# A change to a kernel

A Trainium2 kernel in raw Bass. Each change is traced through the code before it is run; then its result is given, and at the end why.

## The inputs

From the reference program:

~~~python
kernel_name = 'mk_vit_tower_postln_d2_tok_img768_r4_195dc9'
~~~

The reference program's inputs, by name, type and shape:

~~~text
x: float32 [8, 3, 128, 128]
L0_tok_w_patch: float32 [768, 192]
L0_tok_b_patch: float32 [192]
L0_tok_g1: float32 [192]
L0_tok_beta1: float32 [192]
L0_tok_w_qkv: float32 [192, 2304]
L0_tok_w_out: float32 [768, 192]
L0_tok_b_out: float32 [192]
L0_tok_g2: float32 [192]
L0_tok_beta2: float32 [192]
L0_tok_w_ff1: float32 [192, 768]
L0_tok_b_ff1: float32 [768]
L0_tok_w_ff2: float32 [768, 192]
L0_tok_b_ff2: float32 [192]
L0_attn_wq: float32 [4, 192, 192]
L0_attn_wk: float32 [4, 192, 192]
L0_attn_wv: float32 [4, 192, 192]
L0_attn_wo: float32 [4, 192, 192]
L0_attn_w_gate: float32 [192, 768]
L0_attn_w_up: float32 [192, 768]
L0_ffn_v_w: float32 [192]
L0_ffn_v_b: float32 []
L0_ffn_gate_w: float32 [192, 8]
L0_ffn_gate_b: float32 [8]
L0_ffn_w1: float32 [8, 192, 768]
L0_ffn_b1: float32 [8, 768]
L0_ffn_w2: float32 [8, 768, 192]
L0_ffn_b2: float32 [8, 192]
L0_ffn_out_w: float32 [2, 192]
L0_ffn_out_b: float32 [192]
L0_ffn_bk_scale: float32 [192]
L1_attn_log_slope: float32 [12]
L1_attn_Wq: float32 [192, 192]
L1_attn_Wk: float32 [192, 192]
L1_attn_Wv: float32 [192, 192]
L1_attn_Wo: float32 [192, 192]
L1_attn_Wg1: float32 [192, 16]
L1_attn_Wg2: float32 [16, 192]
L1_attn_ln_w: float32 [192]
L1_attn_ln_b: float32 [192]
L1_ffn_moe0_W1: float32 [192, 768]
L1_ffn_moe0_b1: float32 [768]
L1_ffn_moe0_W2: float32 [768, 192]
L1_ffn_moe0_b2: float32 [192]
L1_ffn_A1_W: float32 [5, 192, 768]
L1_ffn_A1_b: float32 [5, 768]
L1_ffn_A2_W: float32 [5, 768, 192]
L1_ffn_A2_b: float32 [5, 192]
L1_ffn_G_W: float32 [6, 192, 2]
L1_ffn_mids: int32 [64]
~~~

## The kernel

This version passes the check below. Parts that the changes do not touch are left out, as marked.

~~~python
from contextlib import ExitStack
import numpy as np
import concourse.bass as bass
from concourse import mybir
F32 = mybir.dt.float32
I32 = mybir.dt.int32
F32R = mybir.dt.float32r
ALU = mybir.AluOpType
ACT = mybir.ActivationFunctionType
AX = mybir.AxisListType
P = 128
B, C, IMG, PATCH = 8, 3, 128, 16
GRID = IMG // PATCH
S = GRID * GRID
T = B * S
NT = T // P
# ... lines 17 to 20 left out
PAIRS = H // 2
DH0 = 64
DH = D // H
MLP = 768
NF = MLP // P
EA = 4
EM = 8
# ... lines 28 to 36 left out
TURNS = ((1, 0), (1, 1), (2, None), (3, None), (4, 0), (4, 1), (5, 0), (5, 1), (6, 0), (6, 1))
def nth(n, g=None):
    return TURNS.index((n, g)) + 1
# ... lines 40 to 46 stand in the diff
    return lane(e) if j else 5
def vit_tower(nc, a, out):
    ctx = ExitStack()
    with ctx:
        def sb(name, shape, dt=F32):
            return ctx.enter_context(nc.sbuf_tensor(name, shape, dt))
# ... lines 53 to 56 left out
            def take(*dims, rows=P):
                n = int(np.prod(dims))
                v = region[0:rows, at[0]:at[0] + n]
                at[0] += n
                assert at[0] <= region.shape[1], at[0]
                names = ["a", "b", "c", "d", "e"][:len(dims)]
                if len(dims) > 1:
                    v = v.rearrange(f"p ({' '.join(names)}) -> p {' '.join(names)}", **dict(zip(names, dims)))
                return v
            return take
        ps = ctx.enter_context(nc.psum_tensor("ps", [P, 8, 512], F32))
# ... lines 68 to 70 left out
        xT = sb("xT", [P, 2, T])
        rowc = sb("rowc", [P, P])
        colc = sb("colc", [P, P])
        bn = sb("bn", [P, NT, 6])
# ... lines 75 to 81 stand in the diff
        pair_i = sb("pair_i", [P, 1], I32)
        pair = sb("pair", [P, 2])
        bc = {n: sb("bc_" + n, [P, D]) for n in
# ... lines 85 to 89 left out
        decay = sb("decay", [P, 8, S])
# ... lines 91 to 96 left out
        take = carve(front)
# ... lines 98 to 110 left out
        take = carve(front[:, 9600:])
# ... lines 112 to 116 left out
        take = carve(front)
        kb = take(2, B, 2, S), take(2, B // 2, 2, S)
        vz = take(2, NT, PAIRS, 2, 2 * DH)
        qm = take(2, B, 2, S), take(2, B // 2, 2, S)
        gsb = carve(front[:, 2 * 3 * B // 2 * 2 * S * 2 + 2 * NT * PAIRS * 4 * DH:])(NT, D)
# ... lines 122 to 127 stand in the diff
        takew = carve(wide)
        raw = takew(2, EA, 4, D)
        rawg = takew(2, 2, MLP)
        takew = carve(wide)
        NSLOT = 3
# ... lines 133 to 149 left out
        xs = Split(halves[:, xs_at:xs_at + 4 * T], T, True)
        w1x = [Split(halves[:, w_at[k]:w_at[k] + 3 * MLP], MLP) for k in (1, 0)]
# ... lines 152 to 159 left out
        take = carve(front[:, last_at:])
# ... lines 161 to 164 left out
        take = carve(front)
# ... lines 166 to 169 left out
        take = carve(halves_f)
        hs = take(2, NF, 2, T)
# ... lines 172 to 174 left out
        hraw = [turned[:, k * T:(k + 1) * T] for k in range(3)] + [
            front[:, raw_at + k * T:raw_at + (k + 1) * T] for k in range(3)]
        take = carve(turned[:, xs_at + 4 * T:])
# ... lines 178 to 181 left out
        take = carve(turned[:, w_at[0]:w_at[0] + 3 * MLP])
# ... lines 183 to 186 left out
        take = carve(turned)
# ... lines 188 to 192 left out
        take = carve(small)
        gw = take(2, EM)
        gwc = take(2, NCLS, 2)
        vw = take(2, 1)
        vb = take(1)
        lg = take(NT, EM)
# ... lines 199 to 204 left out
        combT = take(T)
# ... lines 206 to 220 left out
        vrow, vrev, frow = line[0:1, 0, :], line[0:1, 1, :], line[0:3, 2, :]
        take = carve(line[0:16, 3:5, :].rearrange("p a b -> p (a b)"))
        chA = take(S, rows=16)
        alt = take(S, rows=16)
        chr_ = take(4, rows=16)
        chB = take(S, 2, rows=16)
        chS = take(S, 2, rows=16)
        chE = take(S, 2, rows=8)
        chG = take(2, S, rows=8)
        chQ = take(2, S, rows=8)
        chF = take(2, S, rows=8)
        names = """wpatch_in rows_in bcast_in wout_in ff_in raw_in rawg_in small_in
# ... lines 233 to 236 left out
            wt_mm wt_act wt_dve
            var_ready rstd_ready ln_done
# ... lines 239 to 246 stand in the diff
            e3_mm e3_done pv3_mm og_done decay_exp decay_done dist_ready wos_made zw_mm
            xg_done cl_mm cl_sub cl_exp selm_done hc_mm hc_done hct_mm hct_done yc_mm yc_done cls_mm
# ... lines 249 to 253 left out
        w1_in = [sem(f"w1_in{i}") for i in range(NSLOT)]
        w2_in = [sem(f"w2_in{i}") for i in range(NSLOT)]
        def col(i):
            return colc[:, i:i + 1]
        def two(bank):
            return ps[:, bank:bank + 2, 0:2 * D]
# ... lines 260 to 263 left out
        tok2, xn2 = pairs_of(tok[:, :, :]), pairs_of(xn[:, :, :])
# ... lines 265 to 281 left out
        def _(sp):
            def load(dst, src, name):
                sp.dma_start(dst, src).then_inc(s[name], 16)
            for c in range(C):
                sp.dma_start(xr[:, c, :], a["x"][:, c].rearrange("b (hh r) w -> hh b (r w)", r=8)).then_inc(x_in[c], 16)
# ... lines 287 to 299 left out
            for g in range(2):
                w = heads_of(a["w_qkv"], 3, g)
                for dst, rows, m in ((wqkv[:, 0], slice(0, P), 3), (wqkv[0:DB, 1], slice(P, D), 3),
                                     (wqkv[DB:P, 1, 0:(2 + g) * H * DH0], slice(P, D), 2 + g)):
                    sp.dma_start(heads_of(dst, m, g), w[rows, 0:m]).then_inc(wqkv_in[g], 16)
# ... lines 305 to 329 left out
            sp.wait_ge(s["consts_made"], 1)
# ... lines 331 to 333 left out
            sp.wait_ge(s["mixer_left"], 1)
# ... lines 335 to 344 left out
            load(wg2[DB:DB + 16], a["Wg2"], "s3_in")
            sp.wait_ge(s["wt_mm"], EA)
# ... lines 347 to 352 stand in the diff
                    sp.dma_start(w1s[at, k, min(r0, 1)], a["w1"][e, r0:r0 + n]).then_inc(w1_in[k], 16)
# ... lines 354 to 359 stand in the diff
                for c, (r0, n) in enumerate(CH):
                    load(a1w[0:n, x, c], a["a1w"][x, r0:r0 + n], "a_in")
            sp.wait_ge(s["y_half"], 2)
            for x in range(5):
                load(a2w[:, x], a["a2w"][x].rearrange("(f p) n -> p f n", p=P), "a_in")
            sp.wait_ge(s["pad_made"], 6)
            load(a1w[DB:DB + 1, :, 1, :], a["a1b"].rearrange("(o e) f -> o e f", o=1), "a_in")
            for b in range(B):
                if b % 4 < 2:
                    sp.wait_ge(s["fin_ready"], b // 2 + 1 + (b >= B // 2))
                    send(sp, b)
            sp.wait_ge(s["fin_ready"], 5)
            send(sp, B - 1)
            sp.wait_ge(s["out_done"], 16 * (2 * B + 3))
        @block.gpsimd
        def _(pool):
            steps = [0]
            def link(ins):
                steps[0] += 1
                ins.then_inc(s["pool_step"], 1)
                pool.wait_ge(s["pool_step"], steps[0])
            told = {}
            def tell(ins, name):
                told[name] = told.get(name, 0) + 1
                ins.then_inc(s[name], 1)
                pool.wait_ge(s[name], told[name])
            link(pool.memset(ident[:, :], 0.0))
            tell(pool.affine_select(out=ident[:, :], in_=ident[:, :], compare_op=ALU.not_equal, fill=1.0, base=0,
                                    pattern=[[-1, P]], channel_multiplier=1), "ident_made")
# ... lines 389 to 393 left out
            for h in range(2):
                r = slice(64 * h, 64 * h + 64)
                link(pool.affine_select(out=causal[r], in_=causal[r], compare_op=ALU.is_ge, fill=NEG, base=0,
                                        pattern=[[-1, S]], channel_multiplier=1))
# ... lines 398 to 400 left out
            link(pool.affine_select(out=lower, in_=lower, compare_op=ALU.is_gt, fill=0.0, base=0,
                                    pattern=[[1, EM], [-1, EM]], channel_multiplier=0))
# ... lines 403 to 445 left out
            tell(pool.memset(wT[1][DB:P, 1, :], 0.0), "pad_made")
            norm()
            add_bias("b_ff2", 2)
            pool.wait_ge(s["h_mm"], NF)
# ... lines 450 to 487 stand in the diff
            tell(pool.memset(vbd3, 0.0), "zeros_made")
            pool.wait_ge(s["y_mm"], EM - 1)
            tell(pool.memset(a1w[DB:P, :, 1, :], 0.0), "pad_made")
            norm()
            pool.wait_ge(s["xB_mm"], nth(5, 1))
# ... lines 493 to 496 left out
            pool.wait_ge(s["y_half"], 2)
# ... lines 498 to 504 left out
        def _(act):
# ... lines 506 to 508 left out
            def weights_high(w, raw_w):
                act.activation(w.high, raw_w[:, 0, 0:w.high.shape[1]], ACT.Copy).then_inc(s["wx_hiA"], 1)
                act.activation(w.both, raw_w[:, 1, 0:w.high.shape[1]], ACT.Copy).then_inc(s["wx_hi"], 1)
            def heads_high(g):
# ... lines 513 to 517 left out
                if g == 1:
                    act.activation(wvx.high, heads_of(wqkv[:, 0], 3, g)[:, 2], ACT.Copy)
                    act.activation(wvx.both, heads_of(wqkv[:, 1], 3, g)[:, 2], ACT.Copy).then_inc(s["wv_hi"], 1)
# ... lines 521 to 599 left out
            def hidden(dst, bias0, func, tiles=range(NF)):
                for f in tiles:
                    bank = jobs[0] % 4
                    jobs[0] += 1
# ... lines 604 to 610 stand in the diff
            turned_weights(3)
            def split_by(mask, x, n):
# ... lines 613 to 616 left out
            def qk_out(e, x):
                act.wait_ge(s["qk1_mm"], 3 * e + (1 - x if e == 1 and x < 2 else x) + 1)
                k = e % 2
                if x == 0:
                    ins = split_by(parity, qm[0][:, k], ps[:, lane(e), :])
                elif x == 1:
                    ins = split_by(pair, kb[0][:, k], ps[:, 5, :])
                else:
                    ins = split_by(parity, qm[1][:, k], ps[:, lane(e), 0:4 * S])
                if x == 2 and e >= 1:
                    ins = split_by(pair, kb[1][:, k], ps[:, lane(e), 4 * S:8 * S])
                ins.then_inc(s["qk1_done"], 1)
            def v_out(e, j):
                act.wait_ge(s["v1_mm"], 2 * e + j + 1)
                if j == 0 and e >= 2:
                    act.wait_ge(s["pv1_mm"], NT * (e - 1))
                own = vz[:, e % 2, 2 * j:2 * j + 2].rearrange("p t a h c -> p (t a) (h c)").rearrange(
                    "p x (g d) -> p x g d", d=DH)[:, :, 0:4:3, :]
                act.activation(own, ps[:, v_bank(e, j), 0:2 * D].rearrange("p (x h d) -> p x h d", h=2, d=DH),
                               ACT.Copy).then_inc(s["v1_done"], 1)
            def fT_out(e):
                act.wait_ge(s["wo1_mm"], 2 * e + 1)
                act.activation(fT[:, e, 0, :], ps[:, 2 if e < EA - 1 else 6, :], ACT.Copy).then_inc(s["fT_top"], 1)
                if e < EA - 1:
                    act.wait_ge(s["wo1_mm"], 2 * e + 2)
                    r = slice(DB * (e % 2), DB * (e % 2) + DB)
                    act.activation(fT[r, e // 2 * 2, 1, :], ps[r, 5, :], ACT.Copy).then_inc(s["fT_end"], 1)
            def oT_out(n):
                e, t = divmod(n, NT)
                act.wait_ge(s["pv1_mm"], n + 1)
# ... lines 647 to 651 left out
            def exp1(n):
                act.wait_ge(s["sub1"], n + 1)
                act.activation(p1[:, n % 3], p1[:, n % 3], ACT.Exp, scale=DH ** -0.5).then_inc(s["exp1"], 1)
            def pT1_out(n):
                act.wait_ge(s["t1_mm"], n + 1)
                if n >= 2:
                    act.wait_ge(s["pv1_mm"], n - 1)
                act.activation(pT1[:, n % 2].rearrange("p (a b) c -> p a (b c)", a=2), ps[:, 0:2, 0:3 * P],
                               ACT.Copy).then_inc(s["pT1_done"], 1)
            def fade_out(p):
# ... lines 662 to 664 left out
                if p == PAIRS - 1:
                    ins.then_inc(s["decay_exp"], 1)
            def w1_high(e):
                act.wait_ge(w1_in[e % NSLOT], 48 * (e // NSLOT + 1))
                if e >= 2:
                    act.wait_ge(s["h_mm"], NF * e)
                act.activation(w1x[e % 2].high, w1s[:, e % NSLOT, 0], ACT.Copy)
                act.activation(w1x[e % 2].both, w1s[:, e % NSLOT, 1], ACT.Copy).then_inc(s["w1_hi"], 1)
# ... lines 673 to 677 left out
            v_out(0, 1)
            qk_out(1, 1)
            qk_out(1, 0)
            exp1(1)
# ... lines 682 to 706 stand in the diff
                    w1_high(t - 2)
            fT_out(EA - 1)
            for i in range(NT):
                act.wait_ge(s["gu_mm"], i + 1)
# ... lines 711 to 717 stand in the diff
                    act.wait_ge(s["y_mm"], e - 1)
                act.activation(w2x[:, e % 2, :, 0:D], w2s[:, e % NSLOT], ACT.Copy).then_inc(s["w2_hi"], 1)
            def expert_hidden(e, f):
                bank = jobs[0] % 4
                jobs[0] += 1
                act.wait_ge(s["h_mm"], jobs[0])
                if e >= 1:
                    act.wait_ge(s["h_lo"], NF * (e - 1) + f + 1)
                act.activation(hraw[f], ps[:, bank, :], ACT.Gelu_apprx_tanh,
                               bias=col(R_MOE + NF * e + f)).then_inc(s["h_act"], 1)
            def hidden_high(e, f):
                act.wait_ge(s["h_act"], NF * (e + 1) + f + 1)
                if e >= 2 and f == 0:
# ... lines 731 to 754 stand in the diff
                act.wait_ge(s["v3_mm"], j + 1)
                for h in range(2):
                    r = slice(64 * h, 64 * h + 64)
# ... lines 758 to 769 left out
            act.activation(q3[:, 0, :], ps[:, 0, :], ACT.Silu).then_inc(s["q3_done"], 1)
            act.wait_ge(s["q3_mm"], 2)
            keys(0, P, 1).then_inc(s["q3_done"], 1)
            act.wait_ge(s["q3_mm"], 3)
            act.activation(q3[0:DB, 1, :], ps[0:DB, 2, :], ACT.Silu).then_inc(s["q3_done"], 1)
# ... lines 775 to 781 stand in the diff
            for k in range(2):
                act.wait_ge(s["hc_mm"], k + 1)
                if k == 0:
                    ins = act.activation(hc[:, 0:T], ps[:, 6, :], ACT.Gelu)
# ... lines 786 to 791 left out
            act.activation(cls_l, cls_l, ACT.Exp).then_inc(s["cl_exp"], 1)
# ... lines 793 to 802 left out
        def _(dve):
            steps = [0]
            def link(ins):
                steps[0] += 1
                ins.then_inc(s["dve_step"], 1)
                dve.wait_ge(s["dve_step"], steps[0])
# ... lines 809 to 816 left out
            def weights_low(w, raw_w, n):
# ... lines 818 to 821 left out
                dve.tensor_tensor(w.both[DB:P], raw_w[DB:P, 1, 0:k], w.both[DB:P].bitcast(F32),
                                  ALU.subtract).then_inc(s["wx_lo"], 1)
# ... lines 824 to 931 left out
            for hp in range(PAIRS):
# ... lines 933 to 939 left out
                if hp == 0:
# ... lines 941 to 943 left out
                    dve.tensor_tensor(wvx.both[DB:P], heads_of(wqkv[DB:P, 1], 3, 1)[:, 2],
                                      wvx.both[DB:P].bitcast(F32), ALU.subtract).then_inc(s["wv_lo"], 1)
            toks = [0]
            def residual(branch, g):
                toks[0] += 1
                dve.wait_ge(s["tok_mm"], toks[0])
                dve.tensor_tensor(tok[:, 2 * g:2 * g + 2, :], tok[:, 2 * g:2 * g + 2, :], branch,
                                  ALU.add).then_inc(s["tok_done"], 1)
# ... lines 952 to 972 left out
            residual(two_tiles(7), 1)
            dve.wait_ge(s["xB_mm"], nth(3))
# ... lines 975 to 985 stand in the diff
                                      ps[:, 3 + half, 0:4 * S].rearrange("p (m a j) -> p m a j", m=2, a=2), mask, ALU.add)
# ... lines 987 to 992 stand in the diff
                                  ALU.subtract).then_inc(s["sub1"], 1)
            def softmax1_out(n):
# ... lines 995 to 1004 stand in the diff
                w = w1x[e % 2]
                dve.tensor_tensor(w.low, w1s[:, e % NSLOT, 0], w.high.bitcast(F32), ALU.subtract)
                dve.tensor_tensor(w.both[DB:P], w1s[DB:P, e % NSLOT, 1], w.both[DB:P].bitcast(F32),
                                  ALU.subtract).then_inc(s["w1_lo"], 1)
# ... lines 1009 to 1012 left out
            dve.wait_ge(s["qk1_mm"], 3)
            for y in range(2):
                ins = dve.tensor_scalar(kb[1][:, 0, :, y, :],
                                        ps[:, 7, 4 * S:8 * S].rearrange("p (b j) -> p b j", j=S),
# ... lines 1017 to 1029 stand in the diff
            def gated(g):
                for i in (2 * g, 2 * g + 1):
                    dve.wait_ge(s["silu_done"], i + 1)
                    ins = dve.tensor_tensor(gsb[:, i, :], gsb[:, i, :], ps[:, GU_BANK[i], D:2 * D], ALU.mult)
# ... lines 1034 to 1046 left out
            part_low(nth(4, 1), 1, xs, 5)
            def w2_low(e):
                dve.wait_ge(s["w2_hi"], e + 1)
# ... lines 1050 to 1063 stand in the diff
            link(dve.tensor_tensor(pr, lg, lmx.unsqueeze(2).to_broadcast([P, NT, EM]), ALU.mult))
            for i in range(NT):
                mine = pr[:, i, :].unsqueeze(2).to_broadcast([P, EM, EM])
                other = pr[:, i, :].unsqueeze(1).to_broadcast([P, EM, EM])
# ... lines 1068 to 1076 left out
            link(dve.tensor_reduce(lmx, comb, AX.X, ALU.add))
            link(dve.reciprocal(lmx, lmx))
            dve.tensor_tensor(comb, comb, lmx.unsqueeze(2).to_broadcast([P, NT, EM]),
# ... lines 1080 to 1101 stand in the diff
                dve.wait_ge(s["chE_in"], 16)
                dve.tensor_tensor(chG[:, 0, :], chS[0:8, :, 0], chE[:, ::-1, 0], ALU.add)
                link(dve.tensor_tensor(chG[:, 1, :], chS[0:8, :, 1], chE[:, ::-1, 1], ALU.add))
                dve.tensor_tensor(chG[:, 0, :], chG[:, 0, :], chA[0:8], ALU.subtract)
                link(dve.tensor_scalar(chG[:, 1, :], chG[:, 1, :], 1.0, None, ALU.add))
                link(dve.tensor_tensor(chQ, chG, chG, ALU.mult))
                link(dve.tensor_tensor(chQ[:, 0, :], chQ[:, 0, :], chQ[:, 1, :], ALU.add))
                link(dve.reciprocal(chQ[:, 1, :], chQ[:, 0, :]))
# ... lines 1110 to 1129 stand in the diff
                link(ins)
                for i in range(NT):
# ... lines 1132 to 1164 stand in the diff
            for c in range(2):
                link(dve.bn_stats(bn[:, c, :], wvo3[:, 1, c, :]))
# ... lines 1167 to 1171 left out
            for g in range(2):
                dve.wait_ge(s["y_half"], g + 1)
# ... lines 1174 to 1189 left out
            dve.wait_ge(s["decay_done"], 1)
# ... lines 1191 to 1262 left out
            for j in range(2):
                last = ps[:, 7, 2 * P + 96 * j:2 * P + 96 * j + 96].rearrange("p (g n) -> p g n", g=3)[:, :, 0:3 * B]
# ... lines 1265 to 1308 left out
        def _(pe):
            def mm(o, l, r, start, stop):
                return pe.matmul(o, l, r, start=start, stop=stop)
# ... lines 1312 to 1375 left out
            def turn_part(x, g, normed, banks):
# ... lines 1377 to 1379 left out
                for pair in ([0, 1], [2, 3]) if g is None else (tiles_of(g),):
                    last = g is not None or pair[0] == 2
# ... lines 1382 to 1549 left out
            def up_high(w, x, g, turn):
                pe.wait_ge(s["part_hiA"], parted(turn))
                for f in range(4):
                    at = jobs[0] + f
                    if g == 0:
                        pe.wait_ge(s["h_act"], at - 3)
                    high_half(ps[:, at % 4, half(g)], w, slice(f * P, (f + 1) * P), x, g)
            def up_rest(w, x, g, turn):
                pe.wait_ge(s["part_hi"], parted(turn))
                for f in range(4):
                    both_half(ps[:, (jobs[0] + f) % 4, half(g)], w, slice(f * P, (f + 1) * P), x, g)
                pe.wait_ge(s["part_lo"], parted(turn))
                for f in range(4):
                    ins = low_half(ps[:, (jobs[0] + f) % 4, half(g)], w, slice(f * P, (f + 1) * P), x, g)
                    if g == 1:
                        ins.then_inc(s["h_mm"], 1)
                if g == 1:
                    jobs[0] += 4
# ... lines 1568 to 1607 left out
            def project1(e, x):
                if x == 1 and e == 0:
                    pe.wait_ge(s["wt_act"], EA)
                    pe.wait_ge(s["wt_dve"], EA)
                    pe.nop().then_inc(s["mixer_left"], 1)
                if x == 1 and e == 1:
                    pe.wait_ge(s["v1_done"], 1)
                if x == 0 and e >= 1:
                    pe.wait_ge(s["v1_done"], 2 * e)
                if x == 2:
                    pe.wait_ge(s["qk1_done"], 3 * e + (2 if e == 1 else 1))
                if x < 2:
                    for k in range(2):
                        ins = mm(ps[:, 5 if x else lane(e), :], wT[e][:, k, x * P:(x + 1) * P], xT[:, k, :], k == 0, k == 1)
                else:
                    for m in range(2):
                        at = 2 * P + DB * m
                        for k in range(2):
                            for y in range(2):
                                ins = mm(ps[DB * y:DB * y + DB, 7 if e == 0 and m else lane(e), 4 * S * m:4 * S * (m + 1)],
                                         wT[e][:, k, at:at + DB],
                                         xT[:, k, :].rearrange("p (b n) -> p b n", n=S)[:, y:B:2, :], k == 0, k == 1)
                ins.then_inc(s["qk1_mm"], 1)
            def values_in(e, j):
                pe.wait_ge(s["qk1_done"], 3 * e + 2 + j)
                if e >= 2:
                    pe.wait_ge(s[("fT_end", "fT_top")[j]], e - 1)
                for m in range(2):
                    i = 2 * j + m
                    for k in range(2):
                        ins = mm(ps[:, v_bank(e, j), m * D:m * D + D], xT[:, k, i * P:(i + 1) * P],
                                 wT[e][:, k, 2 * D:3 * D], k == 0, k == 1)
                ins.then_inc(s["v1_mm"], 1)
            def scores1(n):
                e, t = divmod(n, NT)
                if t == 0:
                    pe.wait_ge(s["qk1_done"], 3 * e + 3)
                    if e == 0:
                        pe.wait_ge(s["k1_first"], 1)
                if n >= 1:
                    pe.wait_ge(s["s1_read"], n)
                for c, m in ((0, 0), (0, 1), (1, 0)):
                    for half in range(2):
                        r = slice(DB * half, DB * half + DB)
                        b, at = t if c else 2 * t + m, (2 * c + m) * P
                        ins = mm(ps[:, 3 + half, at:at + P], qm[c][r, e % 2, b].rearrange("p h i -> p (h i)"),
                                 kb[c][r, e % 2, b].rearrange("p a j -> p (a j)"), True, True)
                ins.then_inc(s["s1_mm"], 1)
            def turn1(n):
                pe.wait_ge(s["p1_done"], n + 1)
                if n >= 1:
                    pe.wait_ge(s["pT1_done"], n)
                for p in range(PAIRS):
                    ins = tr(ps[:, p // 3, (p % 3) * P:(p % 3 + 1) * P], p1[:, n % 3, p].rearrange("p m j -> p (m j)"))
                ins.then_inc(s["t1_mm"], 1)
            def values1(n):
                e, t = divmod(n, NT)
                pe.wait_ge(s["pT1_done"], n + 1)
                pe.wait_ge(s["v1_done"], 2 if n == 0 else 2 * e + 1 + t // 2)
# ... lines 1667 to 1676 left out
                ins.then_inc(s["pv1_mm"], 1)
            def join(e, c):
                last = e == EA - 1
                if c == 0:
                    pe.wait_ge(s["oT1_done"], NT * (e + 1))
                if not last:
                    if e + 2 < EA:
                        pe.wait_ge(s["qk1_done"], 3 * (e + 2) + 3)
                    else:
                        pe.wait_ge(s["v1_done"], 2 * EA)
                r0, n = CH[c]
                at = DB * (e % 2) if c else 0
                bank = (6, 0)[c] if last else (2, 5)[c]
                for h in range(2):
                    ins = mm(ps[at:at + n, bank, :], woT[e][0:96, h, r0:r0 + n], oT1[0:96, e % 2, h, :], h == 0, h == 1)
                ins.then_inc(s["wo1_mm"], 1)
# ... lines 1693 to 1698 left out
            first = ((0, 0), (1, 0), (2, 0), (0, 1))
            for x in range(3):
# ... lines 1701 to 1708 stand in the diff
            for n in range(N1):
                e, t = divmod(n, NT)
# ... lines 1711 to 1731 stand in the diff
                    gate_up(t + 1, first)
                else:
                    pe.wait_ge(s["s1_read"], N1)
# ... lines 1735 to 1739 left out
            pe.wait_ge(s["fT_top"], EA)
            gate_up(0, ((3, 0),))
            gate_up(1, ((3, 0),))
            pe.wait_ge(s["fT_end"], EA)
# ... lines 1744 to 1749 left out
            keep_busy(2, 0)
            def gates():
# ... lines 1752 to 1761 stand in the diff
            def down_split(e, tiles):
                w, h = w2x[:, e % 2], hs[:, (e + 1) % 2]
# ... lines 1764 to 1769 stand in the diff
            for e in range(EM):
                pe.wait_ge(s["w1_lo"], e + 1)
                if e == 0:
                    up_high(w1x[0], xs, 0, nth(4, 0))
# ... lines 1774 to 1784 stand in the diff
                else:
                    up(w1x[e % 2], xs, range(2))
                    pe.wait_ge(s["y_done"], e - 1)
                    for i in range(NT):
                        ins = tr(ps[0:EM, 7, i * P:(i + 1) * P], comb[:, i, :])
                    ins.then_inc(s["combT_mm"], 1)
                    up(w1x[e % 2], xs, range(2, 4))
                    pe.wait_ge(s["combT_done"], 1)
                    pe.wait_ge(s["chF_in"], 32)
                    for i in range(NT):
                        mm(two_t(4, i), combT[0:EM, i * P:(i + 1) * P], b2m[0:EM], True, False)
                        ins = mm(two_t(4, i), frow[:, i * P:(i + 1) * P], ow3[0:3], False, True)
                    ins.then_inc(s["extra_mm"], 1)
                    up(w1x[e % 2], xs, range(4, NF))
# ... lines 1799 to 1810 stand in the diff
            turn_part(xn, 0, 4, (2, 5))
            keep_busy(3, 3)
# ... lines 1813 to 1831 left out
            half_product(ps[0:DB + 16, 3, half(1)], w3x, tail3, xs, 1, turn=nth(5, 1)).then_inc(s["gate1_mm"], 1)
            half_product(ps[:, 0, half(1)], w3x, q3_at, xs, 1).then_inc(s["q3_mm"], 1)
            half_product(ps[:, 1, half(1)], w3x, k3_at, xs, 1).then_inc(s["q3_mm"], 1)
            split_product(ps[0:DB, 2, :], w3x, slice(2 * P, 2 * P + DB), xs).then_inc(s["q3_mm"], 1)
# ... lines 1836 to 1961 left out
~~~

## The check

Each version is built for the chip and then run in the instruction-level simulator with its race detector on. The run must end, and the outputs must be finite and agree with the reference within bounds. A version can fail by a data race, a semaphore race, a deadlock, NaN or inf, wrong values, a read of memory that it has not written, or a refusal by the build. The simulator fills memory that was never written with NaN and refuses most reads of bytes that still belong to an earlier tile. The race detector takes semaphore waits and drains, with what follows from them, as order. Queue order serves between TensorE's matmuls and transposes, except in the row-tile case below; on another engine it does not order a compute instruction's write after an earlier compute instruction's read, whatever the distance. It also counts as data races, when nothing orders them, two engines on one PSUM bank and 32-partition quadrant, reads included; two matmuls from different row tiles of one tiling mode into one bank and quadrant; and two Pool instructions in which different Q7 cores both read or both write the same 16 partitions, the cores being counted from each operand's start partition. A wait on an engine's compute instruction covers its earlier compute instructions. Most reads of SBUF or PSUM bytes last written under another tensor's name are refused, padding included.

## Change 1, to the kernel above

~~~diff
--- before.py
+++ after.py
@@ -40,7 +40,6 @@
 def parted(k):
     return sum(n != 3 for n, _ in TURNS[:k])
 GU_BANK = (3, 4, 5, 2)
-CH_DVE, CH_ALL = 3, 9
 def lane(e):
     return 6 if e == 0 else 2
 def v_bank(e, j):
@@ -75,7 +74,7 @@
         mv = sb("mv", [P, NT, 2])
         rstd = sb("rstd", [P, NT])
         neghalf = sb("neghalf", [P, NT])
-        spare = sb("spare", [P, 2])
+        spare = sb("spare", [P, 1])
         causal = sb("causal", [P, S])
         par_i = sb("par_i", [P, 1], I32)
         parity = sb("parity", [P, 2])
@@ -122,6 +121,7 @@
         p1 = take(3, PAIRS, 2, S)
         pT1 = take(2, PAIRS, P)
         mx1 = take(2, 2 * PAIRS)
+        sum1 = take(2, 2 * PAIRS)
         oT1 = take(2, 2, T)
         fT = take(EA, 2, T)
         last_at = 19600
@@ -239,8 +239,8 @@
             q0_mm k0_mm v0_mm q0_done k0_done v0_done s0_mm sub0 exp0 p0_done t0_mm pT0_done
             pv0_mm oT0_done zeros_made
             tok_mm tok_done bias_added
-            mixer_left h_mm h_act h_hi h_lo w2_hi w2_lo chain_dve chain_pool y_mm y_half y_done
-            qk1_mm qk1_done v1_mm v1_done s1_mm s1_read sub1 exp1 t1_mm pT1_done pv1_mm p1_done
+            mixer_left h_mm h_act h_hi h_lo w2_hi w2_lo y_mm y_half y_done
+            qk1_mm qk1_done v1_mm v1_done s1_mm s1_read sub1 exp1 t1_mm pT1_done pv1_mm sum1_done p1_done
             oT1_done wo1_mm fT_top fT_end gu_mm silu_done
             lg_mm lg_sub lg_exp comb_done combT_mm combT_done v_mm chain_in feat_out extra_mm extra_done
             gate1_mm gate1_done gate3_mm gate3_done gate3_out q3_mm q3_done v3_mm v3_done
@@ -347,6 +347,10 @@
             load(m0w2, a["m0w2"].rearrange("(f p) n -> p f n", p=P), "m0_in")
             for e in range(EM):
                 k = e % NSLOT
+                if e == NSLOT:
+                    sp.wait_ge(s["chain_in"], 1)
+                    sp.dma_start(chA[0:8], vrow.rearrange("o (b n) -> o b n", n=S)).then_inc(s["rowmv_in"], 16)
+                    sp.dma_start(chA[8:16], vrev.rearrange("o (b n) -> o b n", n=S)).then_inc(s["rowmv_in"], 16)
                 if e >= NSLOT:
                     sp.wait_ge(s["w1_lo"], e - NSLOT + 1)
                 for r0, n, at in ((0, P, slice(0, P)), (P, DB, slice(0, DB)), (P, DB, slice(DB, P))):
@@ -354,6 +358,11 @@
                 if e >= NSLOT:
                     sp.wait_ge(s["w2_lo"], e - NSLOT + 1)
                 sp.dma_start(w2s[:, k], a["w2"][e].rearrange("(f p) n -> p f n", p=P)).then_inc(w2_in[k], 16)
+            sp.wait_ge(s["chain_in"], 2)
+            sp.dma_start(chE, chS[8:16]).then_inc(s["chE_in"], 16)
+            sp.wait_ge(s["feat_out"], 1)
+            for k in range(2):
+                sp.dma_start(frow[k:k + 1].rearrange("o (b n) -> o b n", n=S), chF[:, k, :]).then_inc(s["chF_in"], 16)
             sp.wait_ge(s["y_mm"], EM - 1)
             sp.wait_ge(s["h_lo"], NF * EM)
             for x in range(5):
@@ -450,38 +459,30 @@
             link(pool.memset(wT[2][DB:P, 1, :], 0.0))
             tell(pool.memset(wT[3][DB:P, 1, :], 0.0), "pad_made")
             tell(pool.memset(vz, 0.0), "zeros_made")
-            pool.wait_ge(s["decay_exp"], 1)
-            for h in range(2):
-                r = slice(64 * h, 64 * h + 64)
-                ins = pool.affine_select(out=decay[r, 0:PAIRS], in_=decay[r, 0:PAIRS], compare_op=ALU.is_ge, fill=0.0, base=0,
-                                         pattern=[[0, PAIRS], [1, S]], channel_multiplier=-1)
-                if h == 0:
-                    link(ins)
-            tell(ins, "decay_done")
+            def decay_cut():
+                pool.wait_ge(s["decay_exp"], 1)
+                for h in range(2):
+                    r = slice(64 * h, 64 * h + 64)
+                    ins = pool.affine_select(out=decay[r, 0:PAIRS], in_=decay[r, 0:PAIRS], compare_op=ALU.is_ge, fill=0.0, base=0,
+                                             pattern=[[0, PAIRS], [1, S]], channel_multiplier=-1)
+                    if h == 0:
+                        link(ins)
+                tell(ins, "decay_done")
+            for n in range(EA * NT):
+                if n == 11:
+                    decay_cut()
+                pk = p1[:, n % 3].rearrange("p a m j -> p (a m) j")
+                pool.wait_ge(s["sum1_done"], n + 1)
+                pool.tensor_tensor(pk, pk, sum1[:, n % 2, :].unsqueeze(2).to_broadcast([P, 2 * PAIRS, S]),
+                                   ALU.mult).then_inc(s["p1_done"], 1)
             norm()
-            pool.wait_ge(s["chain_in"], 1)
-            pool.dma_start(chA[0:8], vrow.rearrange("o (b n) -> o b n", n=S)).then_inc(s["rowmv_in"], 16)
-            pool.dma_start(chA[8:16], vrev.rearrange("o (b n) -> o b n", n=S)).then_inc(s["rowmv_in"], 16)
             tell(pool.memset(wg2[0:DB], 0.0), "pad_made")
-            def chain_step(n):
-                last = chS[:, n - 1, :]
-                link(pool.tensor_tensor(chr_[:, 0:2], last, last, ALU.mult))
-                link(pool.tensor_tensor(chr_[:, 2:3], chr_[:, 0:1], chr_[:, 1:2], ALU.add))
-                link(pool.tensor_tensor(chr_[:, 3:4], chr_[:, 2:3], chB[:, n, 1:2], ALU.pow))
-                link(pool.tensor_tensor(chr_[:, 0:2], last, chr_[:, 3:4].to_broadcast([16, 2]), ALU.mult))
-                return pool.tensor_tensor(chS[:, n, :], chr_[:, 0:2], chB[:, n, :], ALU.add)
-            for k in range(EM - 2):
-                pool.wait_ge(s["chain_dve"], k + 1)
-                for n in range(CH_DVE, CH_ALL):
-                    ins = chain_step(1 + k * CH_ALL + n)
-                    if n < CH_ALL - 1:
-                        link(ins)
-                tell(ins, "chain_pool")
-            pool.wait_ge(s["chain_in"], 2)
-            pool.dma_start(chE, chS[8:16]).then_inc(s["chE_in"], 16)
-            pool.wait_ge(s["feat_out"], 1)
-            for k in range(2):
-                pool.dma_start(frow[k:k + 1].rearrange("o (b n) -> o b n", n=S), chF[:, k, :]).then_inc(s["chF_in"], 16)
+            for e in range(EM):
+                for f in range(NF):
+                    pool.wait_ge(s["h_hi"], NF * e + f + 1)
+                    h = hs[:, (e + 1) % 2, f]
+                    ins = pool.tensor_tensor(h[:, 1, :], hraw[f], h[:, 0, :].bitcast(F32), ALU.subtract)
+                    ins.then_inc(s["h_lo"], 1)
             pool.wait_ge(s["h_mm"], NF * (EM + 1))
             tell(pool.memset(g1T[0:DB], 0.0), "pad_made")
             pool.wait_ge(s["h_lo"], NF * EM)
@@ -604,7 +605,7 @@
                     act.wait_ge(s["h_mm"], jobs[0])
                     act.activation(dst[:, f, :], ps[:, bank, :], func, bias=col(bias0 + f)).then_inc(s["h_act"], 1)
             hidden(ffh, R_FF1, ACT.Gelu)
-            act.activation(spare[:, 0:1], neghalf[:, 0:1], ACT.Exp)
+            act.activation(spare[:, :], neghalf[:, 0:1], ACT.Exp)
             turned_weights(2)
             act.wait_ge(s["xA_mm"], nth(3))
             act.activation(xT[:, 0, :], ps[:, 6, :], ACT.Copy).then_inc(s["xA_out"], 1)
@@ -682,25 +683,28 @@
             N1 = NT * EA
             for n in range(N1):
                 e, t = divmod(n, NT)
+                both = e == 0 and t == 1 or e == 1 and t == 2
                 pT1_out(n)
-                if e < EA - 1:
-                    if t == 0 and e >= 1:
-                        qk_out(e + 1, 0)
-                    elif t == 1:
-                        qk_out(e + 1, 2)
-                    elif t == 3:
-                        v_out(e + 1, 0)
+                if t == 0 and e < EA - 1:
+                    qk_out(e + 1, 2)
+                elif both:
+                    v_out(e + 1, 0)
+                elif e == 0:
+                    qk_out(2, t - 2)
+                elif e == 1 and t == 3:
+                    qk_out(3, 0)
+                elif e == EA - 2 and t >= 2:
+                    v_out(e + 1, t - 2)
+                if e >= 1 and t == (1 if e < EA - 1 else 0):
+                    fT_out(e - 1)
                 if n + 2 < N1:
                     exp1(n + 2)
+                if both:
+                    v_out(e + 1, 1)
+                elif e == 1 and t == 3:
+                    qk_out(3, 1)
                 if 4 <= n < 4 + PAIRS:
                     fade_out(n - 4)
-                if e < EA - 1:
-                    if t == 0 and e >= 1:
-                        qk_out(e + 1, 1)
-                    elif t == 3:
-                        v_out(e + 1, 1)
-                if e >= 1 and t == (2 if e < EA - 1 else 0):
-                    fT_out(e - 1)
                 oT_out(n)
                 if e == EA - 1 and t >= 2:
                     act.wait_ge(s["v1_mm"], 2 * EA)
@@ -711,7 +715,7 @@
                 act.activation(gsb[:, i, :], ps[:, GU_BANK[i], 0:D], ACT.Silu).then_inc(s["silu_done"], 1)
             part_out(nth(4, 0), 0, xs, (7, 6), both_here=True)
             part_out(nth(4, 1), 1, xs, (4, 5))
-            act.activation(spare[:, 1:2], neghalf[:, 0:1], ACT.Exp)
+            act.activation(spare[:, :], neghalf[:, 0:1], ACT.Gelu_apprx_tanh)
             def w2_high(e):
                 act.wait_ge(w2_in[e % NSLOT], 16 * (e // NSLOT + 1))
                 if e >= 2:
@@ -731,24 +735,24 @@
                     act.wait_ge(s["y_mm"], e - 1)
                 act.activation(hs[:, (e + 1) % 2, f, 0, :], hraw[f], ACT.Copy).then_inc(s["h_hi"], 1)
             w2_high(0)
-            act.wait_ge(s["lg_sub"], 1)
-            act.activation(lg, lg, ACT.Exp).then_inc(s["lg_exp"], 1)
-            act.activation(spare[:, 0:1], neghalf[:, 0:1], ACT.Gelu_apprx_tanh)
             for e in range(EM):
                 for f in range(NF):
                     expert_hidden(e, f)
                     if f >= 1:
                         hidden_high(e, f - 1)
+                    if e == 0 and f == 3:
+                        act.wait_ge(s["lg_sub"], 1)
+                        act.activation(lg, lg, ACT.Exp).then_inc(s["lg_exp"], 1)
                 hidden_high(e, NF - 1)
-                if e >= 1:
-                    w2_high(e)
                 if e + 2 < EM:
                     w1_high(e + 2)
+                if e + 1 < EM:
+                    w2_high(e + 1)
                 if e == EM - 2:
                     act.wait_ge(s["s3_in"], 16 * 20)
                     act.wait_ge(s["w1_lo"], EM)
                     weights_high(w3x, wqk3)
-            act.activation(spare[:, 0:1], neghalf[:, 0:1], ACT.Silu)
+            act.activation(spare[:, :], neghalf[:, 0:1], ACT.Silu)
             act.wait_ge(s["zeros_made"], 2)
             for j in range(2):
                 part_out(nth(5, j), j, xs, ((2, 5), (7, 2))[j], both_here=j == 0)
@@ -775,7 +779,7 @@
             act.wait_ge(s["gate3_out"], 1)
             act.activation(gate3[:, 0, :], gate3[:, 0, :], ACT.Sigmoid)
             act.activation(gate3[0:DB, 1, :], gate3[0:DB, 1, :], ACT.Sigmoid).then_inc(s["gate3_done"], 1)
-            act.activation(spare[:, 0:1], neghalf[:, 0:1], ACT.Gelu)
+            act.activation(spare[:, :], neghalf[:, 0:1], ACT.Gelu)
             part_out(nth(6, 0), 0, xs, (4, 5), both_here=True)
             part_out(nth(6, 1), 1, xs, (6, 7))
             hidden(hT[:, 0], R_M0, ACT.Gelu, range(4))
@@ -975,11 +979,10 @@
             dve.tensor_copy(xT[0:DB, 1, :], ps[0:DB, 7, :]).then_inc(s["xB_out"], 1)
             turned_weights(3)
             def softmax1_in(n):
-                k, x = n % 3, n % 2
+                k = n % 3
                 dve.wait_ge(s["s1_mm"], n + 1)
                 if n >= 3:
                     dve.wait_ge(s["t1_mm"], n - 2)
-                pk = p1[:, k].rearrange("p a m j -> p (a m) j")
                 mask = causal[:, :].unsqueeze(1).unsqueeze(1).to_broadcast([P, 2, 2, S])
                 for half in range(2):
                     dve.tensor_tensor(p1[:, k, 2 * half:2 * half + 2].rearrange("p a m j -> p m a j"),
@@ -987,6 +990,9 @@
                 ins = dve.tensor_tensor(p1[:, k, 4:6].rearrange("p a m j -> p m a j"),
                                         ps[:, 3:5, 4 * S:6 * S].rearrange("p m (a j) -> p m a j", a=2), mask, ALU.add)
                 ins.then_inc(s["s1_read"], 1)
+            def softmax1_shift(n):
+                pk = p1[:, n % 3].rearrange("p a m j -> p (a m) j")
+                x = n % 2
                 dve.wait_ge(s["s1_read"], n + 1)
                 link(dve.tensor_reduce(mx1[:, x, :], pk, AX.X, ALU.max))
                 dve.tensor_tensor(pk, pk, mx1[:, x, :].unsqueeze(2).to_broadcast([P, 2 * PAIRS, S]),
@@ -995,10 +1001,10 @@
                 x = n % 2
                 pk = p1[:, n % 3].rearrange("p a m j -> p (a m) j")
                 dve.wait_ge(s["exp1"], n + 1)
-                link(dve.tensor_reduce(mx1[:, x, :], pk, AX.X, ALU.add))
-                link(dve.reciprocal(mx1[:, x, :], mx1[:, x, :]))
-                dve.tensor_tensor(pk, pk, mx1[:, x, :].unsqueeze(2).to_broadcast([P, 2 * PAIRS, S]),
-                                  ALU.mult).then_inc(s["p1_done"], 1)
+                if n >= 2:
+                    dve.wait_ge(s["p1_done"], n - 1)
+                link(dve.tensor_reduce(sum1[:, x, :], pk, AX.X, ALU.add))
+                dve.reciprocal(sum1[:, x, :], sum1[:, x, :]).then_inc(s["sum1_done"], 1)
             dve.wait_ge(s["zeros_made"], 1)
             def w1_low(e):
                 dve.wait_ge(s["w1_hi"], e + 1)
@@ -1017,13 +1023,14 @@
                                         pair[:, y:y + 1], None, ALU.mult)
             ins.then_inc(s["k1_first"], 1)
             softmax1_in(0)
-            softmax1_in(1)
-            softmax1_out(0)
+            softmax1_shift(0)
             N1 = EA * NT
-            for n in range(N1 - 1):
-                if n + 2 < N1:
-                    softmax1_in(n + 2)
-                softmax1_out(n + 1)
+            for n in range(N1):
+                if n + 1 < N1:
+                    softmax1_in(n + 1)
+                softmax1_out(n)
+                if n + 1 < N1:
+                    softmax1_shift(n + 1)
             w1_low(0)
             w1_low(1)
             fT_low(EA - 1)
@@ -1050,14 +1057,19 @@
                 w = w2x[:, e % 2]
                 dve.tensor_tensor(w[:, :, D:2 * D], w2s[:, e % NSLOT], w[:, :, 0:D].bitcast(F32),
                                   ALU.subtract).then_inc(s["w2_lo"], 1)
+            w2_low(0)
             dve.wait_ge(s["small_in"], 16 * 17)
             dve.wait_ge(s["lg_mm"], 1)
             gb = gateb[:, :].unsqueeze(1).to_broadcast([P, NT, EM])
-            link(dve.tensor_tensor(lg, ps[:, 6, 0:NT * EM].rearrange("p (a b) -> p a b", a=NT), gb, ALU.add))
+            link(dve.tensor_tensor(lg, ps[:, 5, 0:NT * EM].rearrange("p (a b) -> p a b", a=NT), gb, ALU.add))
             link(dve.tensor_reduce(lmx, lg, AX.X, ALU.max))
             dve.tensor_tensor(lg, lg, lmx.unsqueeze(2).to_broadcast([P, NT, EM]),
                               ALU.subtract).then_inc(s["lg_sub"], 1)
-            w2_low(0)
+            dve.wait_ge(s["v_mm"], 1)
+            link(dve.tensor_scalar(vrow, ps[0:1, 4, :], vb[0:1], 3.0, ALU.add, ALU.min))
+            link(dve.tensor_scalar(vrow, vrow, -3.0, -2.0, ALU.max, ALU.add))
+            vr = vrow.rearrange("o (b n) -> o b n", n=S)
+            dve.tensor_copy(vrev.rearrange("o (b n) -> o b n", n=S), vr[:, :, ::-1]).then_inc(s["chain_in"], 1)
             dve.wait_ge(s["lg_exp"], 1)
             link(dve.tensor_reduce(lmx, lg, AX.X, ALU.add))
             link(dve.reciprocal(lmx, lmx))
@@ -1080,22 +1092,16 @@
                               ALU.mult).then_inc(s["comb_done"], 1)
             dve.wait_ge(s["comb_done"], 1)
             link(dve.tensor_tensor(ow3[0:3], ow3[0:3], bk3[0:3], ALU.mult))
-            dve.wait_ge(s["v_mm"], 1)
-            link(dve.tensor_scalar(vrow, ps[0:1, 4, :], vb[0:1], 3.0, ALU.add, ALU.min))
-            link(dve.tensor_scalar(vrow, vrow, -3.0, -2.0, ALU.max, ALU.add))
-            vr = vrow.rearrange("o (b n) -> o b n", n=S)
-            dve.tensor_copy(vrev.rearrange("o (b n) -> o b n", n=S), vr[:, :, ::-1]).then_inc(s["chain_in"], 1)
-            def chain_begin():
-                dve.wait_ge(s["rowmv_in"], 32)
-                dve.tensor_tensor(chB[:, :, 0], chA, alt, ALU.mult)
-                link(dve.memset(chB[:, :, 1], -1.0))
-                link(dve.tensor_copy(chS[:, 0, :], chB[:, 0, :]))
+            dve.wait_ge(s["rowmv_in"], 32)
+            dve.tensor_tensor(chB[:, :, 0], chA, alt, ALU.mult)
+            link(dve.memset(chB[:, :, 1], -1.0))
+            link(dve.tensor_copy(chS[:, 0, :], chB[:, 0, :]))
             def chain_step(n):
                 link(dve.tensor_tensor_reduce(out=chr_[:, 0:2], in0=chS[:, n - 1, :], in1=chS[:, n - 1, :], scale=1.0,
                                               scalar=0.0, op0=ALU.mult, op1=ALU.add, accum_out=chr_[:, 2:3]))
                 link(dve.reciprocal(chr_[:, 3:4], chr_[:, 2:3]))
-                return dve.scalar_tensor_tensor(chS[:, n, :], chS[:, n - 1, :], chr_[:, 3:4], chB[:, n, :],
-                                                ALU.mult, ALU.add)
+                link(dve.scalar_tensor_tensor(chS[:, n, :], chS[:, n - 1, :], chr_[:, 3:4], chB[:, n, :],
+                                              ALU.mult, ALU.add))
             def chains_end():
                 dve.tensor_tensor(chS[:, :, 0], chS[:, :, 0], alt, ALU.mult).then_inc(s["chain_in"], 1)
             def features():
@@ -1110,20 +1116,16 @@
                 dve.tensor_tensor(chF[:, 0, :], chG[:, 0, :], chQ[:, 1, :], ALU.mult)
                 link(dve.scalar_tensor_tensor(chF[:, 1, :], chG[:, 1, :], -1.0, chQ[:, 1, :], ALU.mult, ALU.mult))
                 dve.tensor_scalar(chF, chF, 10.0, -10.0, ALU.min, ALU.max).then_inc(s["feat_out"], 1)
-            def chain_part(e):
-                if e >= 1:
-                    dve.wait_ge(s["chain_pool"], e)
-                steps_here = CH_DVE if e < EM - 2 else CH_ALL
-                for n in range(steps_here):
-                    ins = chain_step(1 + e * CH_ALL + n)
-                    if n < steps_here - 1:
-                        link(ins)
-                ins.then_inc(s["chain_dve"], 1)
-                dve.wait_ge(s["chain_dve"], e + 1)
+            PER = 11
+            FIRST = S - PER * (EM - 3)
+            for n in range(1, FIRST):
+                chain_step(n)
             def weighted(dst, src, e, i, part):
                 return dve.scalar_tensor_tensor(dst[:, i, :], ps[:, 4 + i, part * D:part * D + D], comb[:, i, e:e + 1],
                                                 src[:, i, :], ALU.mult, ALU.add)
-            def expert_in(e):
+            w1_low(2)
+            w2_low(1)
+            for e in range(EM - 1):
                 dve.wait_ge(s["y_mm"], e + 1)
                 for i in range(NT):
                     ins = weighted(xn, xn, e, i, 0)
@@ -1132,33 +1134,21 @@
                     ins = weighted(xn, xn, e, i, 1)
                 ins.then_inc(s["y_done"], 1)
                 dve.wait_ge(s["y_done"], e + 1)
-            def hidden_low(e, f):
-                dve.wait_ge(s["h_hi"], NF * e + f + 1)
-                h = hs[:, (e + 1) % 2, f]
-                dve.tensor_tensor(h[:, 1, :], hraw[f], h[:, 0, :].bitcast(F32), ALU.subtract).then_inc(s["h_lo"], 1)
-            for e in range(EM):
-                for f in range(NF):
-                    hidden_low(e, f)
-                    if e == EM - 1 and f == 1:
-                        dve.wait_ge(s["combT_mm"], 1)
-                        dve.tensor_copy(combT[0:EM], ps[0:EM, 7, :]).then_inc(s["combT_done"], 1)
-                    if e == EM - 1 and f == 3:
-                        dve.wait_ge(s["extra_mm"], 1)
-                        dve.tensor_tensor(xn2, xn2, two(4), ALU.add).then_inc(s["extra_done"], 1)
-                        dve.wait_ge(s["extra_done"], 1)
-                if e >= 1:
-                    w2_low(e)
+                if e == EM - 3:
+                    dve.wait_ge(s["combT_mm"], 1)
+                    dve.tensor_copy(combT[0:EM], ps[0:EM, 7, :]).then_inc(s["combT_done"], 1)
+                    dve.wait_ge(s["extra_mm"], 1)
+                    dve.tensor_tensor(xn2, xn2, two(4), ALU.add).then_inc(s["extra_done"], 1)
+                    dve.wait_ge(s["extra_done"], 1)
+                for n in range(FIRST + PER * e, min(S, FIRST + PER * (e + 1))):
+                    chain_step(n)
+                if e + 3 < EM:
+                    w1_low(e + 3)
                 if e + 2 < EM:
-                    w1_low(e + 2)
-                if e == 0:
-                    chain_begin()
-                if e < EM - 1:
-                    chain_part(e)
-                if e == EM - 2:
+                    w2_low(e + 2)
+                if e == EM - 4:
                     chains_end()
                     features()
-                if e >= 1:
-                    expert_in(e - 1)
             weights_low(w3x, wqk3, 4)
             dve.wait_ge(s["s3_in"], 16 * 20)
             dve.wait_ge(s["pad_made"], 4)
@@ -1701,8 +1691,8 @@
                 project1(0, x)
             scores1(0)
             values_in(0, 0)
+            scores1(1)
             values_in(0, 1)
-            scores1(1)
             project1(1, 1)
             project1(1, 0)
             N1 = EA * NT
@@ -1711,21 +1701,21 @@
                 if n + 2 < N1:
                     scores1(n + 2)
                 turn1(n)
-                if e < EA - 1:
-                    if t == 0 and e >= 1:
-                        project1(e + 1, 0)
-                        project1(e + 1, 1)
-                    elif t == 1:
-                        project1(e + 1, 2)
-                    elif t == 2 and e >= 1:
-                        join(e - 1, 0)
-                        join(e - 1, 1)
-                    elif t == 3:
-                        values_in(e + 1, 0)
-                        values_in(e + 1, 1)
-                elif t == 0:
+                if t == 0 and e < EA - 1:
+                    project1(e + 1, 2)
+                elif e == 0 and t == 1 or e == 1 and t == 2:
+                    values_in(e + 1, 0)
+                    values_in(e + 1, 1)
+                elif e == 0:
+                    project1(2, t - 2)
+                elif t == (1 if e < EA - 1 else 0):
                     join(e - 1, 0)
                     join(e - 1, 1)
+                elif e == 1:
+                    project1(3, 0)
+                    project1(3, 1)
+                elif e == EA - 2:
+                    values_in(e + 1, t - 2)
                 elif t < 3:
                     pe.wait_ge(s["fT_top"], EA - 1)
                     pe.wait_ge(s["fT_end"], EA - 1)
@@ -1752,10 +1742,9 @@
                 pe.wait_ge(s["small_in"], 16 * 17)
                 for i in range(NT):
                     for c in range(2):
-                        ins = mm(ps[:, 6, i * EM:(i + 1) * EM], xT[:, c, i * P:(i + 1) * P], gw[:, c, :],
+                        ins = mm(ps[:, 5, i * EM:(i + 1) * EM], xT[:, c, i * P:(i + 1) * P], gw[:, c, :],
                                  c == 0, c == 1)
                 ins.then_inc(s["lg_mm"], 1)
-            def value_row():
                 for c in range(2):
                     ins = mm(ps[0:1, 4, :], vw[:, c, :], xT[:, c, :], c == 0, c == 1)
                 ins.then_inc(s["v_mm"], 1)
@@ -1764,6 +1753,8 @@
                 for i in tiles:
                     own = slice(i * P, (i + 1) * P)
                     for f in range(NF):
+                        if i == 0:
+                            pe.wait_ge(s["h_lo"], NF * e + f + 1)
                         mm(ps[:, 4 + i, 0:2 * D], h[:, f, 0, own], w[:, f, :], f == 0, False)
                         ins = mm(ps[:, 4 + i, 0:256], h[:, f, 1, own], w[:, f, 0:256], False, f == NF - 1)
                 return ins
@@ -1774,11 +1765,10 @@
                     up_rest(w1x[0], xs, 0, nth(4, 0))
                     turn_part(xn, 1, 3, (4, 5))
                     keep_busy(2, 6)
+                    up_high(w1x[0], xs, 1, nth(4, 1))
+                    up_rest(w1x[0], xs, 1, nth(4, 1))
                     part_ready(nth(4, 1))
                     gates()
-                    up_high(w1x[0], xs, 1, nth(4, 1))
-                    up_rest(w1x[0], xs, 1, nth(4, 1))
-                    value_row()
                     up(w1x[0], xs, range(4, NF))
                 elif e < EM - 1:
                     up(w1x[e % 2], xs)
@@ -1799,12 +1789,10 @@
                     pe.wait_ge(s["extra_done"], 1)
                 if e >= 1:
                     pe.wait_ge(s["w2_lo"], e)
-                    pe.wait_ge(s["h_lo"], NF * e)
                     if e >= 2:
                         pe.wait_ge(s["y_done"], e - 1)
                     down_split(e - 1, range(NT)).then_inc(s["y_mm"], 1)
             pe.wait_ge(s["w2_lo"], EM)
-            pe.wait_ge(s["h_lo"], NF * EM)
             pe.wait_ge(s["y_done"], EM - 1)
             for g in range(2):
                 down_split(EM - 1, tiles_of(g)).then_inc(s["y_half"], 1)
~~~

### Trace

1. Hunks in diff order.
- `CH_DVE, CH_ALL` removed; `spare` becomes [P,1]; `sum1` (24 fp32 per partition) is carved after `mx1`.
- Semaphores `chain_dve` and `chain_pool` go, `sum1_done` comes.
- SP takes over the chA, chE and frow DMAs from Pool (`rowmv_in`, `chE_in`, `chF_in`).
- Pool loses the chain. It gains the softmax multiply (`p1`, `sum1`, `p1_done`) and all `h_lo` subtracts; `decay_cut` runs at n==11.
- ACT: attention evacuations reordered; `lg` Exp moves to e==0, f==3; `w1_high` precedes `w2_high(e+1)`.
- DVE: softmax split into in/shift/out; `w2_low(0)` precedes the logits; logits move from bank 6 to bank 5; the `vrow` read of bank 4 comes earlier; the whole chain is on DVE; `hidden_low` is gone.
- PE: attention order changed; `gates` writes banks 5 and 4 after the g=1 half; `down_split` waits on `h_lo` per f; the block waits on `h_lo` are removed.

2. Softmax hand-off. For n=0 DVE sums into `sum1[:,0]`, takes the reciprocal, and raises `sum1_done` to 1. Pool waits for 1, multiplies `p1[:,0]`, and raises `p1_done`. At n=2 DVE reuses `sum1[:,0]` after `dve.wait_ge(s["p1_done"], 1)`, so Pool's read is finished. At n=15 the wait is 14, again slot 1. `p1` slot n%3 is rewritten by `softmax1_in(n)` after `t1_mm >= n-2`, and `turn1(n-3)` had waited for Pool's `p1_done`. Both operands are SBUF, which Pool may touch. `mx1[:,x]` is rewritten two tiles later, after `exp1 >= n-1`, which follows `sub1` of the older tile. This handoff holds.

3. Attention order. Can `qk_out(2,0)` overwrite `qm[0][:,0]` while e=0 scores still read it? PE issues scores 0..4 before `project1(2,0)` at n=2, and ACT waits for its `qk1_mm`, which covers those earlier matmuls. For e=3, `project1(3,0)` at n=7 follows scores up to 9, past the e=1 tiles 4..7.
Banks 2 and 5: `project1(2,0)` waits `v1_done >= 4`, met by `v_out(1,1)` at n=1. `join(0)` at n=5 waits `qk1_done >= 9`, met by `qk_out(2,2)` at n=4. `values_in(2,*)` at n=6 waits `fT_end`/`fT_top >= 1`, given at n=5. `project1(3,0)` waits `v1_done >= 6`, met after `exp1` in ACT's n=6. `join(1)` at n=9 waits 12, met at n=8. `join(2)` at n=12 waits `v1_done >= 8`, met by n=11. No cycle appears.

4. Chain and SP. FIRST = 64 - 11*5 = 9, so steps 1..8 run first, then e=0 runs 9..19 and e=4 runs 53..63. `chains_end` is at e==EM-4==4, after the last step. SP waits `chain_in >= 1` before the e=3 loads. DVE reaches that increment using only w1/w2 loads 0 to 2, so no circle forms. `rowmv_in >= 32` takes both SP DMAs. At the tail, PE e=7 waits `y_done >= 6`, given at DVE e=5 before its `combT_mm` wait. `chF_in` follows the features made at e=4. This closes as well.

5. Pool `h_lo`. It waits `h_hi >= NF*e+f+1`, reads `hraw[f]`, and writes `hs[...,1,:]`. The next write of `hraw[f]` waits `h_lo >= NF*(e-1)+f+1`. Slot reuse in `hs` is covered by ACT's `y_mm >= e-1` at f==0, through `h_hi`. `down_split` waits for each f at i==0, and later tiles follow on the same queue.

6. The removed block `hidden_low` carried another order: `h_lo` came from DVE, so `h_lo >= 6` also covered every DVE instruction before it, among them `vrow` from `ps[0:1, 4, :]`. Which wait now orders that bank 4 read before `down_split(0)` writes `ps[:, 4, 0:2*D]`?
DVE's new order is `w1_low(0)`, `w1_low(1)`, ..., `w2_low(0)` (`w2_lo`=1), the `lg` operations (`lg_sub`=1), `wait v_mm`, then `tensor_scalar(vrow, ps[0:1, 4, :], ...)`.
PE's order after `gates` is `up(w1x[0], xs, range(4, NF))`; at e=1 `w1_lo >= 2`, `up(w1x[1], xs)`, `w2_lo >= 1`, then `h_lo >= 1` and the first matmul into bank 4. The `y_done` wait is only under `if e >= 2`.
`w1_lo`=2 and `w2_lo`=1 are both earlier on DVE than the `vrow` read, so neither covers it.

7. Indirect routes to that read. ACT for e=0 waits `h_mm`, then at f==3 `lg_sub >= 1`. That increment also precedes `vrow` on DVE; it closes the bank 5 logits read, but not bank 4. Following ACT operations are `w1_high(2)` (`w1_in[2]` at 48, `h_mm >= 12`) and `w2_high(1)` (`w2_in[1]`). SP loads for e=2 come before its `chain_in` wait, so they carry nothing from `vrow`. For e=1, `expert_hidden` waits for Pool's `h_lo`. Pool waits only for ACT's `h_hi`, and its earlier softmax waits are older still.
The first increments after `vrow` are `dve_step`, `chain_in` and `comb_done`. SP reads `chain_in` ahead of the e=3 loads, which PE meets only at `w1_lo >= 4`; DVE alone waits on `comb_done` in the printed lines. The body of `up` is left out, but it is shared by the e=0, e=1 and last experts and its visible arguments carry no gate-specific wait.

8. Does the pair count? DVE reads partition 0 of bank 4; PE writes all 128 partitions of bank 4, columns 0..383. They share bytes and quadrant 0. The Trainium skill's PSUM page says two engines on one bank and quadrant must be kept apart by semaphore. `v_mm` orders only PE's earlier value matmul before the read, not the later overwrite. In time the read probably finishes well before the overwrite, after some eight further hidden tiles, so the values would likely be right, but no happens-before edge exists.

9. Bank 5 on the write side: `up_rest` waits `part_lo` for turn (4,1) before `gates`, so DVE's `part_low(..., 5)` is covered, and `part_ready` is called too. For e=2 and on, `y_done >= e-1` orders the DVE reads of banks 4..7, and `y_done`=1 also follows `vrow`. Only `down_split(0)` is exposed.

10. Weighing: softmax, chain, SP and attention order all close, and no deadlock or illegal operand appears. The one fault is the unordered DVE read of bank 4 for `vrow` against PE's first `down_split(0)` matmul, opened by moving `h_lo` to Pool and `w2_low(0)` ahead of the gate reads. It exists on every schedule, since the order is missing from the semaphores. The forecast is a data race on PSUM bank 4, with a small reserve for a wait in unseen lines.

Verdict before the run: it fails with a data race (chance of passing: 14 in 100).

### Result

The version failed with a data race.

~~~text
PsumBankConflict: PSUM bank conflict (core 0): PE WRITE(ps) and the earlier DVE READ(ps) both use PSUM bank 4, partitions 0-31, and nothing orders them: the earlier instruction is DVE instruction #259 and engine PE is only synchronized with DVE instructions through #258.
Prior Instruction I-1795 : DVE TensorScalarPtr wait:S[v_mm]>=1 out=[dt.float32@line_set:[[2560, 1], [1, 512]]] in=[dt.float32@ps_set+2048:[[4096, 1], [1, 512]], dt.float32@small_set+42:[[3540, 1], [1, 1]], 3] op0=AluOpType.add reverse0=False op1=AluOpType.min reverse1=False apply_transpose=False is_tensor_scalar_addr=False is_scalar_tensor_tensor=False is_tensor_tensor_scan=False negate_second_output=False  update:S[dve_step]++1
Current Instruction I-4309 :  PE Matmult wait:S[h_lo]>=1 out=[dt.float32@ps_set+2048:[[4096, 128], [1, 384]]] in=[dt.float32r@halves_f_51_set+13824:[[22960, 128], [1, 384]], dt.float32r@halves_f_51_set+6144:[[22960, 128], [1, 128]]] start_tensor_calc=True stop_tensor_calc=False tile_size=(128, 128) tile_position=(0, 0) 
~~~

## Trying a fix

Steps 6 to 9 found this fault: the message's DVE instruction #259 is the `vrow` read of bank 4, PE is synchronized only through #258, and I-4309, waiting `h_lo` >= 1, is the first matmul of `down_split(0)`. PE needs a wait on `chain_in`, raised after that read.

~~~diff
--- before.py
+++ after.py
@@ -1790,4 +1790,6 @@
                 if e >= 1:
                     pe.wait_ge(s["w2_lo"], e)
+                    if e == 1:
+                        pe.wait_ge(s["chain_in"], 1)
                     if e >= 2:
                         pe.wait_ge(s["y_done"], e - 1)
~~~

The first `chain_in` increment follows both bank 4 and bank 5 gate reads on DVE. It needs only `gates`, issued by PE at e=0, and loads and weights already under way, so no circle forms. The second increment comes later on the same engine, after the counted one, and cannot race the wait. Later experts keep `y_done`. The remaining risk is a second fault in the chain, tail or left-out lines, which the first stop hid. Chance of passing: 80 in 100.

The patched version passed the check.

The run confirms that the wait on `chain_in` closes the bank 4 pair and brings no deadlock or second fault in the simulator; the patched version was not run on a chip. It cures the fault: the awaited increment follows the read. It gives up only the freedom to start `down_split(0)` before the second `vrow` step and the `vrev` copy. Pool keeps `h_lo`.

## Why change 1 failed

The deciding rule is in the message and on the Trainium skill's PSUM page: two engines on one bank and quadrant need a semaphore. In the earlier kernel `hidden_low` ran on DVE after the `vrow` read, so `pe.wait_ge(s["h_lo"], NF * e)` with e=1, value 6, also covered that read.

Such an overlap on a chip raises `PSUM_COLLISION` and can corrupt the read; here an overwrite that came ahead of the read would also destroy the value row. Whether the timing ever overlaps was not run.

The trace in hindsight. The forecast before the first run was right. Steps 6 and 7 decided it, naming the read, the overwriting matmul and the lost `h_lo` order.

Step 10 is partly false: "opened by moving `h_lo` to Pool and `w2_low(0)` ahead of the gate reads". `w2_low(0)` already preceded the `vrow` read in the passing kernel, so it was the `h_lo` move to Pool, with Pool's `chain_in` wait gone, that opened the hole.

Step 7 is false in "which PE meets only at `w1_lo >= 4`". ACT's `w1_high(3)` waits for `w1_in[0]` at 96 before the e=2 hidden tiles, so `h_act` likely brings that order to PE during e=2, still after `down_split(0)`.

Step 7 also leaned on the left-out body of `up`; the message settles that it supplies no order beyond #258. The patched version's pass bears out the no-deadlock reading of steps 3 and 4 in the simulator.

To carry over. When the increments of a semaphore move to another engine, list the earlier reads and writes on the old engine that the wait also covered. For each one that conflicts with a later access of the waiting engine, by shared bytes or by PSUM bank and quadrant, find another chain of order that reaches past it, or add a wait.
